# A change to a kernel

A Trainium2 kernel in raw Bass. Each change is traced through the code before it is run; then its result is given, and at the end why.

## The inputs

From the reference program:

~~~python
kernel_name = 'mk_hybrid_d1_jaxref_r4_5c5912'
~~~

The reference program's inputs, by name, type and shape:

~~~text
L0_attn_a_x: float32 [8, 512, 256]
L0_attn_a_W_in: float32 [1024, 256]
L0_attn_a_conv_w: float32 [512, 4]
L0_attn_a_conv_b: float32 [512]
L0_attn_a_W_x: float32 [96, 512]
L0_attn_a_W_dt: float32 [512, 64]
L0_attn_a_b_dt: float32 [512]
L0_attn_a_A_log: float32 [512, 16]
L0_attn_a_D_param: float32 [512]
L0_attn_a_W_out: float32 [256, 512]
L0_attn_b_Wr: float32 [1024, 256]
L0_attn_b_br: float32 [1024]
L0_attn_b_Wk: float32 [1024, 256]
L0_attn_b_bk: float32 [1024]
L0_attn_b_Wv: float32 [1024, 256]
L0_attn_b_bv: float32 [1024]
L0_attn_b_Wo: float32 [256, 1024]
L0_attn_b_bo: float32 [256]
L0_attn_b_time_decay: float32 [1024]
L0_attn_b_U: float32 [1024]
L0_ffn_w_gate: int32 [768, 256]
L0_ffn_w_up: int32 [768, 256]
L0_ffn_w_down: int32 [256, 768]
~~~

## The kernel

This version passes the check below.

~~~python
import numpy as np
import concourse.bass as bass
from concourse import mybir
from contextlib import ExitStack
NSEQ, T, C = 8, 512, 256
DIN, NST, TAPS, RANK = 512, 16, 4, 64
HID = 768
ATT = 1024
P = 128
KC, JD, FM, CT, TT = C // P, DIN // P, HID // P, ATT // P, T // P
EPS_LN = 1e-5
EPS = float(np.exp(-1 / 12))
MIX = (EPS / 2.0, EPS + 0.3 / 11, EPS)
LO, HI = -20.0, 10.0
PC = {}
_at = 0
for _n, _w in (("conv_w", JD * TAPS), ("conv_b", JD), ("b_dt", JD), ("A_log", JD * NST), ("D", JD),
               ("br", CT), ("bk", CT), ("bv", CT), ("decay", CT), ("U", CT)):
    PC[_n] = _at
    _at += _w
NPAR = _at
STEPS = JD // 2 * NST
M_HEAD = ([("m_norm", 0)] + [("m_in", m) for m in range(2 * JD)] + [("m_conv", k) for k in range(TAPS)]
          + [("m_xproj", 0)])
M_DT = [("m_dt", j) for j in range(JD)]
M_SCAN = []
for _jp in range(JD // 2):
    M_SCAN += [("m_step", _jp * NST + n) for n in range(NST)] + [("m_gate", _jp)]
M_POST = [("m_post", 0)]
FFN1 = [("r_norm", 0)] + [("r_up", m) for m in range(FM)] + [("r_down", h) for h in range(2)]
MIXING = [("r_norm", 1), ("r_mix", 0)]
RECEPT = [("r_recept", c) for c in range(CT)]
KV = [("r_kv", c) for c in range(CT)] + [("r_kvlast", 0)] + [("r_wo", h) for h in range(2)]
FFN2 = [("r_norm", 2)] + [("r_up", FM + m) for m in range(FM)] + [("r_down", 2 + h) for h in range(2)]
WEIGHT = {"m_norm": 3, "m_in": 2, "m_conv": 2.5, "m_xproj": 6, "m_dt": 3, "m_step": 3.2, "m_gate": 2.5,
          "r_norm": 3, "r_up": 3.4, "r_down": 5, "r_mix": 5, "r_recept": 1.7, "r_kv": 8, "r_kvlast": 2, "r_wo": 7}
def merged(a, b):
    ta, tb = (sum(WEIGHT[k] for k, _ in x) for x in (a, b))
    out, i, j, da, db = [], 0, 0, 0.0, 0.0
    while i < len(a) or j < len(b):
        if j == len(b) or (i < len(a) and da / ta <= db / tb):
            da += WEIGHT[a[i][0]]
            out.append(a[i])
            i += 1
        else:
            db += WEIGHT[b[j][0]]
            out.append(b[j])
            j += 1
    return out
MAMBA = M_HEAD + M_DT + M_SCAN + M_POST
REST = FFN1 + MIXING + RECEPT + KV + FFN2
BOTH = (merged(FFN1, M_HEAD) + merged(MIXING, M_DT) + merged(RECEPT + KV + FFN2, M_SCAN) + M_POST)
def gate_banks():
    uses, n = {}, 0
    for unit, i in REST:
        if unit == "r_up":
            uses[i] = n
        n += {"r_norm": KC, "r_up": 1, "r_recept": 1, "r_kv": 2}.get(unit, 0)
    return uses
GATE_BANK = gate_banks()
class Signal:
    def __init__(self, sem, per, first=0):
        self.sem, self.per, self.first = sem, per, first
def at(signal, seq, count):
    return seq * signal.per + (signal.first + count)
def hybrid_block(nc, x, w_in, w_x, w_dt, w_out, w_gate, w_up, w_down, w_r, w_k, w_v, w_o, b_o, params,
                 ident_in, steps_left, out):
    f32, bf16, i32 = mybir.dt.float32, mybir.dt.bfloat16, mybir.dt.int32
    ALU, ACT = mybir.AluOpType, mybir.ActivationFunctionType
    x_v = x.rearrange("s (t p) c -> s p t c", p=P)
    out_v = out.rearrange("s (t p) c -> s p t c", p=P)
    with ExitStack() as ctx:
        def sb(name, shape, dt=f32):
            return ctx.enter_context(nc.sbuf_tensor(name, shape, dt))
        def bank(name):
            return ctx.enter_context(nc.psum_tensor(name, [P, T], f32))
        def signal(name, per, first=0):
            return Signal(ctx.enter_context(nc.semaphore(name)), per, first)
        win = sb("win", [P, KC, 2 * DIN])
        wx_dt = sb("wx_dt", [P, JD, RANK])
        wx_bc = sb("wx_bc", [P, JD, 3, 2 * NST])
        wdt = sb("wdt", [RANK, DIN])
        wout = sb("wout", [P, JD, C])
        wgate = sb("wgate", [P, KC, HID])
        wup = sb("wup", [P, KC, HID])
        wdown = sb("wdown", [P, FM, C])
        wr, wk, wv = (sb(n, [P, KC, ATT]) for n in ("wr", "wk", "wv"))
        wo = sb("wo", [P, CT, C])
        bo = sb("bo", [1, C])
        par = sb("par", [P, NPAR])
        neg_a = sb("neg_a", [P, JD * NST])
        neg_w = sb("neg_w", [P, CT])
        ubk = sb("ubk", [P, CT])
        half_br = sb("half_br", [P, CT])
        ident = sb("ident", [P, P])
        select = sb("select", [3 * 2 * NST, 2 * NST, P], bf16)
        t_left = sb("t_left", [P, T])
        ones = sb("ones", [P, P])
        minus_half = sb("minus_half", [P, TT])
        xin = sb("xin", [P, TT, C])
        xnT = sb("xnT", [P, KC, T])
        xs = sb("xs", [P, JD, T + TAPS - 1])
        xc = sb("xc", [P, JD, T])
        sz = sb("sz", [P, JD, T])
        dtx = sb("dtx", [P, JD, T])
        u1 = sb("u1", [P, 2, T])
        dtr = sb("dtr", [RANK, T])
        bcf = u1[0:3 * 2 * NST, 0, :]
        bc3 = sb("bc3", [3 * 2 * NST, T], bf16)
        b_all = sb("b_all", [P, 2, T])
        decay = sb("decay", [P, 4, T])
        bu = sb("bu", [P, 2, T])
        h = sb("h", [P, 3, T])
        hc = sb("hc", [P, 2, T])
        dt = xs[:, :, TAPS - 1:]
        xr = sb("xr", [P, TT, C])
        xT = sb("xT", [P, KC, T + 2])
        mix = sb("mix", [P, 3, KC, T])
        hf = mix[:, :, :, :].rearrange("p a k t -> p (a k) t")
        yr = sb("yr", [P, CT, T])
        kv = sb("kv", [P, 4, T])
        ek, vv, eu, ev = (kv[:, i, :] for i in range(4))
        xnr = kv[:, 0:2, :].rearrange("p a (t c) -> p (a t) c", c=C)
        xout = kv[:, 2:4, :].rearrange("p a (t c) -> p (a t) c", c=C)
        sums = sb("sums", [P, 2, T + 1])
        sg = sums[:, :, 1:]
        num, den, rec = (sb(n, [P, T]) for n in ("num", "den", "rec"))
        stats = {f: sb(f + "_stats", [P, TT, 6]) for f in "mr"}
        moments = {f: sb(f + "_moments", [P, TT, 2]) for f in "mr"}
        var_eps = {f: sb(f + "_var_eps", [P, TT]) for f in "mr"}
        rstd = {f: sb(f + "_rstd", [P, TT]) for f in "mr"}
        ps_m = bank("ps_m")
        ps_c = [bank(f"ps_c{i}") for i in range(2)]
        ps_y = [bank(f"ps_y{i}") for i in range(2)]
        ps_r = [bank(f"ps_r{i}") for i in range(2)]
        ps_v = bank("ps_v")
        weights_in = signal("weights_in", 0)
        par_in = signal("par_in", 0)
        ffn_in = signal("ffn_in", 0)
        pool_const = signal("pool_const", 0)
        setup_act = signal("setup_act", 0)
        setup_dve = signal("setup_dve", 0)
        carried = signal("carried", 0)
        x_loaded = signal("x_loaded", 32)
        out_stored = signal("out_stored", 16, first=16)
        n_stats = {"m": signal("m_stat", TT), "r": signal("r_stat", 3 * TT)}
        n_moments = {"m": signal("m_mom", TT), "r": signal("r_mom", 3 * TT)}
        n_var = {"m": signal("m_var", 1), "r": signal("r_var", 3)}
        n_rstd = {"m": signal("m_rstd_done", 1), "r": signal("r_rstd_done", 3)}
        n_normed = {"m": signal("m_normed", 1), "r": signal("r_normed", 3)}
        n_turned = {"m": signal("m_turned", KC), "r": signal("r_turned", 3 * KC)}
        m_full = signal("m_full", KC + 2 * JD + 2 + JD + STEPS)
        xs_ready = signal("xs_ready", JD)
        sz_ready = signal("sz_ready", JD)
        conv_tap = signal("conv_tap", JD * TAPS)
        xc_ready = signal("xc_ready", JD)
        dtr_ready = signal("dtr_ready", 1)
        bcf_ready = signal("bcf_ready", 1)
        bc_split = signal("bc_split", 5)
        sp_abs = signal("sp_abs", JD)
        sp_relu = signal("sp_relu", JD)
        sp_exp = signal("sp_exp", JD)
        sp_u = signal("sp_u", JD)
        sp_rest = signal("sp_rest", JD)
        sp_sum = signal("sp_sum", JD)
        sp_ln = signal("sp_ln", JD)
        dt_ready = signal("dt_ready", JD)
        dtx_ready = signal("dtx_ready", JD)
        b_ready = signal("b_ready", STEPS)
        decay_ready = signal("decay_ready", 2 * STEPS)
        bu_ready = signal("bu_ready", 2 * STEPS)
        scanned = signal("scanned", 2 * STEPS)
        hc_ready = signal("hc_ready", 2 * STEPS)
        y_added = signal("y_added", 2 * STEPS)
        c_full = signal("c_full", STEPS + 2)
        y_read = signal("y_read", JD)
        gated = signal("gated", JD)
        m_done = signal("m_done", 2)
        r_full = signal("r_full", 3 * KC + 2 * FM + 3 * CT)
        v_full = signal("v_full", 2 * FM + 6)
        v_read = signal("v_read", 2 * FM + 6)
        sg_ready = signal("sg_ready", 2 * FM)
        gate_read = signal("gate_read", FM)
        mix_scaled = signal("mix_scaled", 3 * KC)
        mix_ready = signal("mix_ready", 3 * KC)
        recept_ready = signal("recept_ready", CT)
        kb_ready = signal("kb_ready", CT)
        eu_ready = signal("eu_ready", CT)
        vv_ready = signal("vv_ready", CT)
        k_decayed = signal("k_decayed", CT)
        k_clipped = signal("k_clipped", CT)
        e_ready = signal("e_ready", CT)
        eu_clipped = signal("eu_clipped", CT)
        ev_ready = signal("ev_ready", CT)
        euv_ready = signal("euv_ready", CT)
        den_ready = signal("den_ready", CT)
        e_summed = signal("e_summed", CT)
        ev_summed = signal("ev_summed", CT)
        num_ready = signal("num_ready", CT)
        ln_ready = signal("ln_ready", CT)
        rec_ready = signal("rec_ready", CT)
        newton = signal("newton", 3 * CT)
        wkv_ready = signal("wkv_ready", CT)
        def col(name, i):
            return par[:, PC[name] + i:PC[name] + i + 1]
        def channel_tile(s):
            return 2 * (s // (2 * NST)) + s % 2
        def sequences(engine, run):
            run(MAMBA, 0, None)
            with engine.Fori(0, NSEQ - 1) as b:
                run(BOTH, b + 1, b)
            run(REST, None, NSEQ - 1)
        block = ctx.enter_context(nc.Block())
        @block.sync
        def _(sp):
            sp.sem_inc(out_stored.sem, 16)
            sp.dma_start(xin[:, :, :], x_v[0]).then_inc(x_loaded.sem, 16)
            sp.dma_start(par[:, :], params).then_inc(par_in.sem, 16)
            kp = "(k p) n -> p k n"
            sp.dma_start(ident[:, :], ident_in).then_inc(par_in.sem, 16)
            for dst, src in ((win[:, :, :], w_in.rearrange(kp, p=P)),
                             (wx_dt[:, :, :], w_x[:, 0:RANK].rearrange(kp, p=P)),
                             (wx_bc[:, :, 0, :], w_x[:, RANK:].rearrange(kp, p=P)),
                             (wx_bc[:, :, 1, :], w_x[:, RANK:].rearrange(kp, p=P)),
                             (wx_bc[:, :, 2, :], w_x[:, RANK:].rearrange(kp, p=P)),
                             (wdt[:, :], w_dt),
                             (wout[:, :, :], w_out.rearrange(kp, p=P)),
                             (wr[:, :, :], w_r.rearrange(kp, p=P)),
                             (wk[:, :, :], w_k.rearrange(kp, p=P)),
                             (wv[:, :, :], w_v.rearrange(kp, p=P)),
                             (wo[:, :, :], w_o.rearrange(kp, p=P)),
                             (bo[:, :], b_o)):
                sp.dma_start(dst, src).then_inc(weights_in.sem, 16)
            for dst, src in ((wgate, w_gate), (wup, w_up), (wdown, w_down)):
                sp.dma_start(dst[:, :, :].bitcast(i32), src.rearrange(kp, p=P)).then_inc(ffn_in.sem, 16)
            sp.dma_start(t_left[:, :], steps_left.to_broadcast([P, T])).then_inc(ffn_in.sem, 16)
            def reload(m):
                sp.wait_ge(n_turned["m"].sem, at(n_turned["m"], m, KC))
                sp.dma_start(xin[:, :, :], x_v[m]).then_inc(x_loaded.sem, 16)
            reload(0)
            with sp.Fori(0, NSEQ - 1) as b:
                sp.wait_ge(m_done.sem, at(m_done, b, 2))
                sp.dma_start(xin[:, :, :], x_v[b + 1]).then_inc(x_loaded.sem, 16)
                reload(b + 1)
                sp.wait_ge(v_read.sem, at(v_read, b, v_read.per))
                sp.dma_start(out_v[b], xout).then_inc(out_stored.sem, 16)
            sp.wait_ge(v_read.sem, at(v_read, NSEQ - 1, v_read.per))
            sp.dma_start(out_v[NSEQ - 1], xout).then_inc(out_stored.sem, 16)
            sp.wait_ge(out_stored.sem, at(out_stored, NSEQ - 1, 16))
        @block.gpsimd
        def _(pool):
            pool.memset(select[:, :, :], 0.0).then_inc(pool_const.sem, 1)
            pool.memset(minus_half[:, :], -0.5).then_inc(pool_const.sem, 1)
            pool.memset(ones[:, :], 1.0).then_inc(pool_const.sem, 1)
            pool.memset(xs[:, :, 0:TAPS - 1], 0.0).then_inc(pool_const.sem, 1)
            pool.memset(xT[:, :, 0:1], 0.0).then_inc(pool_const.sem, 1)
            pool.memset(xT[:, :, T + 1:T + 2], 0.0).then_inc(pool_const.sem, 1)
            pool.memset(sums[:, :, 0:1], 0.0).then_inc(pool_const.sem, 1)
            pool.wait_ge(pool_const.sem, 7)
            for part in range(3):
                rows = select[2 * NST * part:2 * NST * (part + 1), :, :]
                pool.affine_select(out=rows, in_=rows, compare_op=ALU.not_equal, fill=1.0, base=0,
                                   pattern=[[-1, 2 * NST], [0, P]], channel_multiplier=1)\
                    .then_inc(pool_const.sem, 1)
            pool.wait_ge(pool_const.sem, 10)
            def norm(f, seq, i):
                pool.wait_ge(n_var[f].sem, at(n_var[f], seq, i + 1))
                pool.tensor_tensor(rstd[f][:, :], var_eps[f][:, :], minus_half[:, :], ALU.pow)\
                    .then_inc(n_rstd[f].sem, 1)
            def run(units, m, r):
                for unit, i in units:
                    if unit == "m_norm":
                        norm("m", m, 0)
                    elif unit == "r_norm":
                        norm("r", r, i)
                    elif unit == "m_dt":
                        pool.wait_ge(dt_ready.sem, at(dt_ready, m, i + 1))
                        pool.tensor_tensor(dtx[:, i, :], dt[:, i, :], xc[:, i, :], ALU.mult)\
                            .then_inc(dtx_ready.sem, 1)
                    elif unit == "m_step":
                        pool.wait_ge(b_ready.sem, at(b_ready, m, i + 1))
                        if i == 0:
                            pool.wait_ge(dtx_ready.sem, at(dtx_ready, m, JD))
                        for s in (2 * i, 2 * i + 1):
                            if s >= 2:
                                pool.wait_ge(scanned.sem, at(scanned, m, s - 1))
                            pool.tensor_tensor(bu[:, s % 2, :], dtx[:, channel_tile(s), :], b_all[:, i % 2, :],
                                               ALU.mult).then_inc(bu_ready.sem, 1)
                    elif unit == "r_mix":
                        pool.wait_ge(n_turned["r"].sem, at(n_turned["r"], r, 2 * KC))
                        pool.sem_inc(carried.sem, 1)
                        for q in range(3):
                            for k in range(KC):
                                pool.tensor_scalar(mix[:, q, k, :], xT[:, k, 0:T], MIX[q], 1.0, ALU.mult, ALU.mult)\
                                    .then_inc(mix_scaled.sem, 1)
                    elif unit == "r_kv":
                        pool.wait_ge(eu_ready.sem, at(eu_ready, r, i + 1))
                        pool.sem_inc(carried.sem, 1)
                        pool.tensor_scalar(eu, eu, float(np.exp(np.float32(HI))), float(np.exp(np.float32(LO))),
                                           ALU.min, ALU.max).then_inc(eu_clipped.sem, 1)
                        pool.wait_ge(vv_ready.sem, at(vv_ready, r, i + 1))
                        pool.wait_ge(eu_clipped.sem, at(eu_clipped, r, i + 1))
                        if i:
                            pool.wait_ge(wkv_ready.sem, at(wkv_ready, r, i))
                        pool.tensor_tensor(num[:, :], eu, vv, ALU.mult).then_inc(euv_ready.sem, 1)
                        pool.wait_ge(e_ready.sem, at(e_ready, r, i + 1))
                        pool.tensor_tensor(ev, ek, vv, ALU.mult).then_inc(ev_ready.sem, 1)
                        pool.wait_ge(e_summed.sem, at(e_summed, r, i + 1))
                        pool.tensor_tensor(den[:, :], sums[:, 0, 0:T], eu, ALU.add).then_inc(den_ready.sem, 1)
            sequences(pool, run)
        @block.scalar
        def _(act):
            act.wait_ge(par_in.sem, 32)
            a0 = PC["A_log"]
            act.activation(neg_a[:, :], par[:, a0:a0 + JD * NST], ACT.Exp).then_inc(setup_act.sem, 1)
            act.wait_ge(pool_const.sem, 7)
            act.wait_ge(setup_dve.sem, 7)
            def turned(f, seq, i, src, full, first, dst):
                for k in range(KC):
                    act.wait_ge(full.sem, at(full, seq, first + k + 1))
                    act.copy(dst[k], src[k][:, :]).then_inc(n_turned[f].sem, 1)
            def reciprocal(r, c):
                act.wait_ge(den_ready.sem, at(den_ready, r, c + 1))
                act.activation(rec[:, :], den[:, :], ACT.Ln).then_inc(ln_ready.sem, 1)
                act.wait_ge(ln_ready.sem, at(ln_ready, r, c + 1))
                act.activation(rec[:, :], rec[:, :], ACT.Exp, scale=-1.0).then_inc(rec_ready.sem, 1)
            def run(units, m, r):
                mf, rf = [0], [0]
                def from_m():
                    mf[0] += 1
                    act.wait_ge(m_full.sem, at(m_full, m, mf[0]))
                    return ps_m
                def from_r():
                    rf[0] += 1
                    act.wait_ge(r_full.sem, at(r_full, r, rf[0]))
                    return ps_r[(rf[0] - 1) % 2]
                for unit, i in units:
                    if unit == "m_norm":
                        for k in range(KC):
                            src = from_m()
                            act.copy(xnT[:, k, :], src[:, :]).then_inc(n_turned["m"].sem, 1)
                    elif unit == "m_in":
                        src = from_m()
                        if i < JD:
                            act.copy(xs[:, i, TAPS - 1:], src[:, :]).then_inc(xs_ready.sem, 1)
                        else:
                            act.activation(sz[:, i - JD, :], src[:, :], ACT.Silu).then_inc(sz_ready.sem, 1)
                    elif unit == "m_xproj":
                        for j in range(JD):
                            act.wait_ge(conv_tap.sem, at(conv_tap, m, JD * (TAPS - 1) + j + 1))
                            act.activation(xc[:, j, :], xc[:, j, :], ACT.Silu).then_inc(xc_ready.sem, 1)
                        src = from_m()
                        act.copy(dtr[:, :], src[0:RANK, :]).then_inc(dtr_ready.sem, 1)
                        src = from_m()
                        act.copy(bcf[:, :], src[0:6 * NST, :]).then_inc(bcf_ready.sem, 1)
                    elif unit == "m_dt":
                        if i == 0:
                            act.preload_act_table_set("natural_log_exp_and_others")
                        src, bias = from_m(), col("b_dt", i)
                        act.activation(dtx[:, i, :], src[:, :], ACT.Abs, bias=bias).then_inc(sp_abs.sem, 1)
                        act.activation(dt[:, i, :], src[:, :], ACT.Relu, bias=bias).then_inc(sp_relu.sem, 1)
                        act.wait_ge(sp_abs.sem, at(sp_abs, m, i + 1))
                        act.activation(dtx[:, i, :], dtx[:, i, :], ACT.Exp, scale=-1.0).then_inc(sp_exp.sem, 1)
                        act.wait_ge(sp_rest.sem, at(sp_rest, m, i + 1))
                        act.activation(u1[:, i % 2, :], u1[:, i % 2, :], ACT.Ln).then_inc(sp_ln.sem, 1)
                    elif unit == "m_step":
                        if i >= 2:
                            act.wait_ge(bu_ready.sem, at(bu_ready, m, 2 * i - 2))
                        src = from_m()
                        act.copy(b_all[:, i % 2, :], src[:, :]).then_inc(b_ready.sem, 1)
                        if i == 0:
                            act.wait_ge(dt_ready.sem, at(dt_ready, m, JD))
                        for s in (2 * i, 2 * i + 1):
                            j, n = channel_tile(s), i % NST
                            if s >= 4:
                                act.wait_ge(scanned.sem, at(scanned, m, s - 3))
                            act.activation(decay[:, s % 4, :], dt[:, j, :], ACT.Exp,
                                           scale=neg_a[:, j * NST + n:j * NST + n + 1]).then_inc(decay_ready.sem, 1)
                    elif unit == "r_norm":
                        for k in range(KC):
                            src = from_r()
                            act.copy(xT[:, k, 1:T + 1], src[:, :]).then_inc(n_turned["r"].sem, 1)
                    elif unit == "r_up":
                        src = from_r()
                        if i % FM >= 2:
                            act.wait_ge(v_read.sem, at(v_read, r, i - 1 + (4 if i >= FM else 0)))
                        if i < FM:
                            act.activation(sg[:, i % 2, :], src[:, :], ACT.Silu).then_inc(sg_ready.sem, 1)
                        else:
                            act.activation(sg[:, i % 2, :], src[:, :], ACT.Tanh, scale=0.5).then_inc(sg_ready.sem, 1)
                    elif unit == "r_recept":
                        src = from_r()
                        act.activation(yr[:, i, :], src[:, :], ACT.Tanh, bias=half_br[:, i:i + 1], scale=0.5)\
                            .then_inc(recept_ready.sem, 1)
                    elif unit == "r_kv":
                        if i == 0:
                            act.preload_act_table_set("natural_log_exp_and_others")
                        src = from_r()
                        if i:
                            act.wait_ge(e_summed.sem, at(e_summed, r, i))
                            act.wait_ge(den_ready.sem, at(den_ready, r, i))
                        else:
                            act.wait_ge(out_stored.sem, at(out_stored, r, 0))
                        act.activation(ek, src[:, :], ACT.Identity, bias=col("bk", i)).then_inc(kb_ready.sem, 1)
                        act.activation(eu, src[:, :], ACT.Exp, bias=ubk[:, i:i + 1]).then_inc(eu_ready.sem, 1)
                        src = from_r()
                        act.activation(vv, src[:, :], ACT.Identity, bias=col("bv", i)).then_inc(vv_ready.sem, 1)
                        if i:
                            reciprocal(r, i - 1)
                        act.wait_ge(k_clipped.sem, at(k_clipped, r, i + 1))
                        act.activation(ek, ek, ACT.Exp).then_inc(e_ready.sem, 1)
                    elif unit == "r_kvlast":
                        reciprocal(r, CT - 1)
            sequences(act, run)
        @block.vector
        def _(dve):
            dve.wait_ge(par_in.sem, 32)
            d0, k0, q0 = PC["decay"], PC["bk"], PC["U"]
            dve.tensor_scalar(neg_w[:, :], par[:, d0:d0 + CT], 0.0, -1.0, ALU.max, ALU.mult)\
                .then_inc(setup_dve.sem, 1)
            dve.tensor_tensor(ubk[:, :], par[:, q0:q0 + CT], par[:, k0:k0 + CT], ALU.add).then_inc(setup_dve.sem, 1)
            r0 = PC["br"]
            dve.tensor_scalar(half_br[:, :], par[:, r0:r0 + CT], 0.5, None, ALU.mult).then_inc(setup_dve.sem, 1)
            dve.wait_ge(setup_act.sem, 1)
            dve.tensor_scalar(neg_a[:, :], neg_a[:, :], -1.0, None, ALU.mult).then_inc(setup_dve.sem, 1)
            dve.wait_ge(ffn_in.sem, 64)
            for w in (wgate, wup, wdown):
                dve.tensor_scalar(w[:, :, :], w[:, :, :].bitcast(i32), float(np.float32(1.0 / 127.0)), None, ALU.mult)\
                    .then_inc(setup_dve.sem, 1)
            dve.wait_ge(pool_const.sem, 7)
            def norm(f, seq, i, src, dst):
                for t in range(TT):
                    dve.bn_stats(stats[f][:, t, :], src[:, t, :]).then_inc(n_stats[f].sem, 1)
                for t in range(TT):
                    dve.wait_ge(n_stats[f].sem, at(n_stats[f], seq, TT * i + t + 1))
                    dve.sem_inc(carried.sem, 1)
                    dve.bn_aggr(moments[f][:, t, :], stats[f][:, t, :]).then_inc(n_moments[f].sem, 1)
                dve.wait_ge(n_moments[f].sem, at(n_moments[f], seq, TT * (i + 1)))
                dve.tensor_scalar(var_eps[f][:, :], moments[f][:, :, 1], EPS_LN, None, ALU.add)\
                    .then_inc(n_var[f].sem, 1)
                dve.wait_ge(n_rstd[f].sem, at(n_rstd[f], seq, i + 1))
                for t in range(TT):
                    last = dve.tensor_scalar(dst[:, t, :], src[:, t, :], moments[f][:, t, 0:1], rstd[f][:, t:t + 1],
                                             ALU.subtract, ALU.mult)
                last.then_inc(n_normed[f].sem, 1)
            def times_c(m, s):
                dve.wait_ge(scanned.sem, at(scanned, m, s + 1))
                dve.wait_ge(c_full.sem, at(c_full, m, s // 2 + 1))
                if s >= 2:
                    dve.wait_ge(y_added.sem, at(y_added, m, s - 1))
                dve.tensor_tensor(hc[:, s % 2, :], h[:, s % 3, :], ps_c[s // 2 % 2][:, :], ALU.mult)\
                    .then_inc(hc_ready.sem, 1)
            def weighted(r, c):
                dve.wait_ge(rec_ready.sem, at(rec_ready, r, c + 1))
                dve.tensor_tensor(den[:, :], den[:, :], rec[:, :], ALU.mult).then_inc(newton.sem, 1)
                dve.wait_ge(newton.sem, at(newton, r, 3 * c + 1))
                dve.scalar_tensor_tensor(den[:, :], den[:, :], 2.0, rec[:, :], ALU.subtract, ALU.mult)\
                    .then_inc(newton.sem, 1)
                dve.wait_ge(num_ready.sem, at(num_ready, r, c + 1))
                dve.wait_ge(newton.sem, at(newton, r, 3 * c + 2))
                dve.scalar_tensor_tensor(num[:, :], den[:, :], -0.5, num[:, :], ALU.mult, ALU.mult)\
                    .then_inc(newton.sem, 1)
                dve.wait_ge(recept_ready.sem, at(recept_ready, r, c + 1))
                dve.wait_ge(newton.sem, at(newton, r, 3 * c + 3))
                dve.scalar_tensor_tensor(yr[:, c, :], yr[:, c, :], 1.0, num[:, :], ALU.add, ALU.mult)\
                    .then_inc(wkv_ready.sem, 1)
            def run(units, m, r):
                vf = [0]
                def from_v():
                    vf[0] += 1
                    dve.wait_ge(v_full.sem, at(v_full, r, vf[0]))
                def add_residual(half, dst):
                    from_v()
                    dve.tensor_tensor(dst[:, 2 * half:2 * half + 2, :].rearrange("p t c -> p (t c)"), ps_v[:, :],
                                      xr[:, 2 * half:2 * half + 2, :].rearrange("p t c -> p (t c)"), ALU.add)\
                        .then_inc(v_read.sem, 1)
                for unit, i in units:
                    if unit == "m_norm":
                        dve.wait_ge(x_loaded.sem, at(x_loaded, m, 16))
                        norm("m", m, 0, xin, xin)
                    elif unit == "m_conv":
                        for j in range(JD):
                            if i == 0:
                                dve.wait_ge(xs_ready.sem, at(xs_ready, m, j + 1))
                                dve.tensor_scalar(xc[:, j, :], xs[:, j, 0:T], col("conv_w", TAPS * j), col("conv_b", j),
                                                  ALU.mult, ALU.add).then_inc(conv_tap.sem, 1)
                            else:
                                dve.wait_ge(conv_tap.sem, at(conv_tap, m, JD * (i - 1) + j + 1))
                                dve.scalar_tensor_tensor(xc[:, j, :], xs[:, j, i:i + T], col("conv_w", TAPS * j + i),
                                                         xc[:, j, :], ALU.mult, ALU.add).then_inc(conv_tap.sem, 1)
                    elif unit == "m_xproj":
                        n2, n4, n6 = 2 * NST, 4 * NST, 6 * NST
                        dve.wait_ge(bcf_ready.sem, at(bcf_ready, m, 1))
                        dve.tensor_copy(bc3[:, :], bcf[:, :]).then_inc(bc_split.sem, 1)
                        dve.wait_ge(bc_split.sem, at(bc_split, m, 1))
                        dve.tensor_tensor(bcf[:, :], bcf[:, :], bc3[:, :], ALU.subtract).then_inc(bc_split.sem, 1)
                        dve.wait_ge(bc_split.sem, at(bc_split, m, 2))
                        dve.tensor_copy(bc3[n2:n4, :], bcf[n2:n4, :]).then_inc(bc_split.sem, 1)
                        dve.tensor_copy(bc3[n4:n6, :], bcf[n4:n6, :]).then_inc(bc_split.sem, 1)
                        dve.wait_ge(bc_split.sem, at(bc_split, m, 4))
                        dve.tensor_tensor(bc3[n4:n6, :], bcf[n4:n6, :], bc3[n4:n6, :], ALU.subtract)\
                            .then_inc(bc_split.sem, 1)
                    elif unit == "m_dt":
                        u = u1[:, i % 2, :]
                        if i == 0:
                            dve.wait_ge(bc_split.sem, at(bc_split, m, 5))
                        dve.wait_ge(sp_exp.sem, at(sp_exp, m, i + 1))
                        dve.tensor_scalar(u, dtx[:, i, :], 1.0, None, ALU.add).then_inc(sp_u.sem, 1)
                        dve.wait_ge(sp_u.sem, at(sp_u, m, i + 1))
                        dve.scalar_tensor_tensor(dtx[:, i, :], u, 1.0, dtx[:, i, :], ALU.subtract, ALU.subtract)\
                            .then_inc(sp_rest.sem, 1)
                        dve.wait_ge(sp_rest.sem, at(sp_rest, m, i + 1))
                        dve.wait_ge(sp_ln.sem, at(sp_ln, m, i + 1))
                        dve.tensor_tensor(u, u, dtx[:, i, :], ALU.subtract).then_inc(sp_sum.sem, 1)
                        dve.wait_ge(sp_sum.sem, at(sp_sum, m, i + 1))
                        dve.wait_ge(sp_relu.sem, at(sp_relu, m, i + 1))
                        dve.tensor_tensor(dt[:, i, :], dt[:, i, :], u, ALU.add).then_inc(dt_ready.sem, 1)
                    elif unit == "m_step":
                        for s in (2 * i, 2 * i + 1):
                            dve.wait_ge(decay_ready.sem, at(decay_ready, m, s + 1))
                            dve.wait_ge(bu_ready.sem, at(bu_ready, m, s + 1))
                            if s >= 3:
                                dve.wait_ge(hc_ready.sem, at(hc_ready, m, s - 2))
                            dve.tensor_tensor_scan(h[:, s % 3, :], decay[:, s % 4, :], bu[:, s % 2, :], 0.0,
                                                   ALU.mult, ALU.add).then_inc(scanned.sem, 1)
                            if s % (2 * NST):
                                times_c(m, s - 1)
                    elif unit == "m_gate":
                        times_c(m, 2 * NST * (i + 1) - 1)
                        for j in (2 * i, 2 * i + 1):
                            dve.wait_ge(y_added.sem, at(y_added, m, 2 * NST * (i + 1) - 1 + j % 2))
                            dve.scalar_tensor_tensor(dtx[:, j, :], xc[:, j, :], col("D", j), ps_y[j % 2][:, :],
                                                     ALU.mult, ALU.add).then_inc(y_read.sem, 1)
                        for j in (2 * i, 2 * i + 1):
                            dve.wait_ge(sz_ready.sem, at(sz_ready, m, j + 1))
                            dve.wait_ge(y_read.sem, at(y_read, m, j + 1))
                            dve.tensor_tensor(dtx[:, j, :], dtx[:, j, :], sz[:, j, :], ALU.mult)\
                                .then_inc(gated.sem, 1)
                    elif unit == "m_post":
                        dve.wait_ge(x_loaded.sem, at(x_loaded, m, 32))
                        for half in range(2):
                            part = slice(2 * half, 2 * half + 2)
                            dve.wait_ge(c_full.sem, at(c_full, m, STEPS + half + 1))
                            dve.tensor_tensor(xr[:, part, :].rearrange("p t c -> p (t c)"), ps_c[half][:, :],
                                              xin[:, part, :].rearrange("p t c -> p (t c)"), ALU.add)\
                                .then_inc(m_done.sem, 1)
                    elif unit == "r_norm":
                        if i == 0:
                            dve.wait_ge(m_done.sem, at(m_done, r, 2))
                        else:
                            dve.wait_ge(v_read.sem, at(v_read, r, vf[0]))
                        norm("r", r, i, xr, xnr)
                    elif unit == "r_up":
                        dve.wait_ge(sg_ready.sem, at(sg_ready, r, i + 1))
                        if i < FM:
                            from_v()
                            dve.tensor_tensor(hf[:, i, :], ps_v[:, :], sg[:, i % 2, :], ALU.mult)\
                                .then_inc(v_read.sem, 1)
                        else:
                            gate = ps_r[GATE_BANK[i] % 2]
                            dve.scalar_tensor_tensor(sg[:, i % 2, :], sg[:, i % 2, :], 1.0, gate[:, :],
                                                     ALU.add, ALU.mult).then_inc(gate_read.sem, 1)
                            dve.wait_ge(gate_read.sem, at(gate_read, r, i - FM + 1))
                            from_v()
                            dve.scalar_tensor_tensor(hf[:, i - FM, :], sg[:, i % 2, :], 0.5, ps_v[:, :],
                                                     ALU.mult, ALU.mult).then_inc(v_read.sem, 1)
                    elif unit == "r_down":
                        add_residual(i % 2, xr if i < 2 else xout)
                    elif unit == "r_wo":
                        add_residual(i, xr)
                    elif unit == "r_mix":
                        for q in range(3):
                            for k in range(KC):
                                dve.wait_ge(mix_scaled.sem, at(mix_scaled, r, KC * q + k + 1))
                                dve.scalar_tensor_tensor(mix[:, q, k, :], xT[:, k, 2:T + 2], 1.0 - MIX[q],
                                                         mix[:, q, k, :], ALU.mult, ALU.add)\
                                    .then_inc(mix_ready.sem, 1)
                    elif unit == "r_kv":
                        dve.wait_ge(kb_ready.sem, at(kb_ready, r, i + 1))
                        dve.scalar_tensor_tensor(ek, t_left[:, :], neg_w[:, i:i + 1], ek, ALU.mult, ALU.add)\
                            .then_inc(k_decayed.sem, 1)
                        dve.wait_ge(k_decayed.sem, at(k_decayed, r, i + 1))
                        dve.tensor_scalar(ek, ek, LO, HI, ALU.max, ALU.min).then_inc(k_clipped.sem, 1)
                        if i:
                            weighted(r, i - 1)
                        dve.wait_ge(e_ready.sem, at(e_ready, r, i + 1))
                        if i:
                            dve.wait_ge(den_ready.sem, at(den_ready, r, i))
                        dve.tensor_tensor_scan(sums[:, 0, 1:], ones[:, 0:1].to_broadcast([P, T]), ek, 0.0, ALU.mult, ALU.add)\
                            .then_inc(e_summed.sem, 1)
                        dve.wait_ge(ev_ready.sem, at(ev_ready, r, i + 1))
                        dve.tensor_tensor_scan(sums[:, 1, 1:], ones[:, 0:1].to_broadcast([P, T]), ev, 0.0, ALU.mult, ALU.add)\
                            .then_inc(ev_summed.sem, 1)
                        dve.wait_ge(ev_summed.sem, at(ev_summed, r, i + 1))
                        dve.wait_ge(euv_ready.sem, at(euv_ready, r, i + 1))
                        dve.tensor_tensor(num[:, :], sums[:, 1, 0:T], num[:, :], ALU.add).then_inc(num_ready.sem, 1)
                    elif unit == "r_kvlast":
                        weighted(r, CT - 1)
            sequences(dve, run)
        @block.tensor
        def _(pe):
            pe.wait_ge(par_in.sem, 32)
            pe.wait_ge(weights_in.sem, 12 * 16)
            pe.wait_ge(pool_const.sem, 10)
            pe.wait_ge(setup_dve.sem, 7)
            def turn(src, k, dst, full):
                for t in range(TT):
                    last = pe.transpose(dst[:, P * t:P * (t + 1)], src[:, t, P * k:P * (k + 1)], ident[:, :])
                last.then_inc(full.sem, 1)
            def project(dst, pairs, full):
                for n, (lhs, rhs) in enumerate(pairs):
                    last = pe.matmul(dst, lhs, rhs, start=n == 0, stop=n == len(pairs) - 1)
                last.then_inc(full.sem, 1)
            def to_tokens(dst, half, acts, weights, tiles, full, bias):
                for t in (2 * half, 2 * half + 1):
                    d = dst[:, C * (t % 2):C * (t % 2 + 1)]
                    if bias:
                        pe.matmul(d, ones[0:1, 0:P], bo[:, :], start=True, stop=False)
                    for k in range(tiles):
                        last = pe.matmul(d, acts[:, k, P * t:P * (t + 1)], weights[:, k, :],
                                         start=k == 0 and not bias, stop=k == tiles - 1)
                last.then_inc(full.sem, 1)
            def run(units, m, r):
                m_freed, r_freed, v_uses = [], [], [0]
                def to_m(freed, count):
                    if m_freed:
                        pe.wait_ge(m_freed[-1][0].sem, at(m_freed[-1][0], m, m_freed[-1][1]))
                    m_freed.append((freed, count))
                    return ps_m
                def to_r(freed, count):
                    if len(r_freed) >= 2:
                        pe.wait_ge(r_freed[-2][0].sem, at(r_freed[-2][0], r, r_freed[-2][1]))
                    r_freed.append((freed, count))
                    return ps_r[(len(r_freed) - 1) % 2]
                def to_v():
                    if v_uses[0]:
                        pe.wait_ge(v_read.sem, at(v_read, r, v_uses[0]))
                    v_uses[0] += 1
                    return ps_v
                def spread(i):
                    n = i % NST
                    pe.matmul(to_m(b_ready, i + 1)[:, :], select[:, n, :], bc3[:, :], start=True, stop=True)\
                        .then_inc(m_full.sem, 1)
                    if i >= 2:
                        pe.wait_ge(hc_ready.sem, at(hc_ready, m, 2 * i - 2))
                    pe.matmul(ps_c[i % 2][:, :], select[:, NST + n, :], bc3[:, :], start=True, stop=True)\
                        .then_inc(c_full.sem, 1)
                def add_y(s):
                    n = s // 2 % NST
                    if n == 0 and s >= 2 * NST:
                        pe.wait_ge(y_read.sem, at(y_read, m, channel_tile(s) - 1))
                    pe.wait_ge(hc_ready.sem, at(hc_ready, m, s + 1))
                    pe.matmul(ps_y[s % 2][:, :], ident[:, :], hc[:, s % 2, :], start=n == 0, stop=n == NST - 1)\
                        .then_inc(y_added.sem, 1)
                for unit, i in units:
                    if unit == "m_norm":
                        pe.wait_ge(n_normed["m"].sem, at(n_normed["m"], m, 1))
                        for k in range(KC):
                            turn(xin, k, to_m(n_turned["m"], k + 1), m_full)
                    elif unit == "m_in":
                        if i == 0:
                            pe.wait_ge(n_turned["m"].sem, at(n_turned["m"], m, KC))
                        dst = to_m(xs_ready, i + 1) if i < JD else to_m(sz_ready, i - JD + 1)
                        project(dst[:, :], [(win[:, k, P * i:P * (i + 1)], xnT[:, k, :]) for k in range(KC)], m_full)
                    elif unit == "m_xproj":
                        pe.wait_ge(xc_ready.sem, at(xc_ready, m, JD))
                        project(to_m(dtr_ready, 1)[0:RANK, :],
                                [(wx_dt[:, j, :], xc[:, j, :]) for j in range(JD)], m_full)
                        project(to_m(bcf_ready, 1)[0:6 * NST, :],
                                [(wx_bc[:, j, :, :].rearrange("p a b -> p (a b)"), xc[:, j, :]) for j in range(JD)],
                                m_full)
                    elif unit == "m_dt":
                        if i == 0:
                            pe.wait_ge(dtr_ready.sem, at(dtr_ready, m, 1))
                        project(to_m(sp_relu, i + 1)[:, :], [(wdt[:, P * i:P * (i + 1)], dtr[:, :])], m_full)
                    elif unit == "m_step":
                        if i == 0:
                            pe.wait_ge(bc_split.sem, at(bc_split, m, 5))
                            spread(0)
                        if i + 1 < STEPS:
                            spread(i + 1)
                        if i % NST:
                            add_y(2 * i - 2)
                            add_y(2 * i - 1)
                    elif unit == "m_gate":
                        add_y(2 * NST * (i + 1) - 2)
                        add_y(2 * NST * (i + 1) - 1)
                    elif unit == "m_post":
                        pe.wait_ge(gated.sem, at(gated, m, JD))
                        for half in range(2):
                            to_tokens(ps_c[half], half, dtx, wout, JD, c_full, False)
                    elif unit == "r_norm":
                        pe.wait_ge(n_normed["r"].sem, at(n_normed["r"], r, i + 1))
                        for k in range(KC):
                            turn(xnr, k, to_r(n_turned["r"], KC * i + k + 1), r_full)
                    elif unit == "r_up":
                        if i % FM == 0:
                            pe.wait_ge(n_turned["r"].sem, at(n_turned["r"], r, KC if i == 0 else 3 * KC))
                        f = i % FM
                        project((to_r(sg_ready, i + 1) if i < FM else to_r(gate_read, i - FM + 1))[:, :],
                                [(wgate[:, k, P * f:P * (f + 1)], xT[:, k, 1:T + 1]) for k in range(KC)], r_full)
                        project(to_v()[:, :],
                                [(wup[:, k, P * f:P * (f + 1)], xT[:, k, 1:T + 1]) for k in range(KC)], v_full)
                    elif unit == "r_down":
                        to_tokens(to_v(), i % 2, hf, wdown, FM, v_full, False)
                    elif unit == "r_recept":
                        if i == 0:
                            pe.wait_ge(mix_ready.sem, at(mix_ready, r, KC))
                        project(to_r(recept_ready, i + 1)[:, :],
                                [(wr[:, k, P * i:P * (i + 1)], mix[:, 0, k, :]) for k in range(KC)], r_full)
                    elif unit == "r_kv":
                        if i == 0:
                            pe.wait_ge(mix_ready.sem, at(mix_ready, r, 3 * KC))
                        project(to_r(eu_ready, i + 1)[:, :],
                                [(wk[:, k, P * i:P * (i + 1)], mix[:, 1, k, :]) for k in range(KC)], r_full)
                        project(to_r(vv_ready, i + 1)[:, :],
                                [(wv[:, k, P * i:P * (i + 1)], mix[:, 2, k, :]) for k in range(KC)], r_full)
                    elif unit == "r_wo":
                        if i == 0:
                            pe.wait_ge(wkv_ready.sem, at(wkv_ready, r, CT))
                        to_tokens(to_v(), i, yr, wo, CT, v_full, True)
            sequences(pe, run)
def kernel(**inputs):
    import concourse.bacc as bacc
    from concourse.bass_utils import run_bass_kernel_spmd
    a = {k.replace("L0_attn_", "").replace("L0_", ""): np.asarray(v) for k, v in inputs.items()}
    def tiles(v, n):
        return v.reshape(n, P, -1).transpose(1, 0, 2).reshape(P, -1)
    params = np.concatenate([tiles(a["a_conv_w"], JD), tiles(a["a_conv_b"], JD), tiles(a["a_b_dt"], JD),
                             tiles(a["a_A_log"], JD), tiles(a["a_D_param"], JD), tiles(a["b_br"], CT),
                             tiles(a["b_bk"], CT), tiles(a["b_bv"], CT), tiles(a["b_time_decay"], CT),
                             tiles(a["b_U"], CT)], axis=1)
    arrays = {"x": a["a_x"], "w_in": a["a_W_in"].T, "w_x": a["a_W_x"].T, "w_dt": a["a_W_dt"].T,
              "w_out": a["a_W_out"].T, "w_gate": a["ffn_w_gate"].T, "w_up": a["ffn_w_up"].T,
              "w_down": a["ffn_w_down"].T, "w_r": a["b_Wr"].T, "w_k": a["b_Wk"].T, "w_v": a["b_Wv"].T,
              "w_o": a["b_Wo"].T, "b_o": a["b_bo"].reshape(1, C), "params": params,
              "ident": np.eye(P, dtype=np.float32),
              "steps_left": np.arange(T - 1, -1, -1, dtype=np.float32).reshape(1, T)}
    arrays = {k: np.ascontiguousarray(v) for k, v in arrays.items()}
    nc = bacc.Bacc("TRN2", target_bir_lowering=False, num_devices=1)
    args = [nc.dram_tensor(f"{k}_dram", v.shape, mybir.dt.from_np(v.dtype), kind="ExternalInput").ap()
            for k, v in arrays.items()]
    out = nc.dram_tensor("out_dram", (NSEQ, T, C), mybir.dt.float32, kind="ExternalOutput").ap()
    hybrid_block(nc, *args, out)
    r = run_bass_kernel_spmd(nc, [{f"{k}_dram": v for k, v in arrays.items()}], core_ids=[0])
    return r.results[0]["out_dram"]
~~~

## The check

Each version is built for the chip and then run in the instruction-level simulator with its race detector on. The run must end, and the outputs must be finite and agree with the reference within bounds. A version can fail by a data race, a semaphore race, a deadlock, NaN or inf, wrong values, a read of memory that it has not written, or a refusal by the build. The simulator fills memory that was never written with NaN and refuses most reads of bytes that still belong to an earlier tile.

## Change 1, to the kernel above

~~~diff
--- before.py
+++ after.py
@@ -98,20 +98,20 @@
         ones = sb("ones", [P, P])
         minus_half = sb("minus_half", [P, TT])
         xin = sb("xin", [P, TT, C])
-        xnT = sb("xnT", [P, KC, T])
         xs = sb("xs", [P, JD, T + TAPS - 1])
         xc = sb("xc", [P, JD, T])
         sz = sb("sz", [P, JD, T])
         dtx = sb("dtx", [P, JD, T])
         u1 = sb("u1", [P, 2, T])
-        dtr = sb("dtr", [RANK, T])
         bcf = u1[0:3 * 2 * NST, 0, :]
         bc3 = sb("bc3", [3 * 2 * NST, T], bf16)
-        b_all = sb("b_all", [P, 2, T])
+        b_all = sb("b_all", [P, 3, T])
         decay = sb("decay", [P, 4, T])
+        xnT = decay[:, 0:KC, :]
+        dtr = b_all[0:RANK, 0, :]
         bu = sb("bu", [P, 2, T])
         h = sb("h", [P, 3, T])
-        hc = sb("hc", [P, 2, T])
+        hc = sb("hc", [P, 4, T])
         dt = xs[:, :, TAPS - 1:]
         xr = sb("xr", [P, TT, C])
         xT = sb("xT", [P, KC, T + 2])
@@ -267,6 +267,13 @@
                 pool.wait_ge(n_var[f].sem, at(n_var[f], seq, i + 1))
                 pool.tensor_tensor(rstd[f][:, :], var_eps[f][:, :], minus_half[:, :], ALU.pow)\
                     .then_inc(n_rstd[f].sem, 1)
+            def inputs(m, i):
+                pool.wait_ge(b_ready.sem, at(b_ready, m, i + 1))
+                for s in (2 * i, 2 * i + 1):
+                    if s >= 2:
+                        pool.wait_ge(scanned.sem, at(scanned, m, s - 1))
+                    pool.tensor_tensor(bu[:, s % 2, :], dtx[:, channel_tile(s), :], b_all[:, i % 3, :],
+                                       ALU.mult).then_inc(bu_ready.sem, 1)
             def run(units, m, r):
                 for unit, i in units:
                     if unit == "m_norm":
@@ -278,14 +285,11 @@
                         pool.tensor_tensor(dtx[:, i, :], dt[:, i, :], xc[:, i, :], ALU.mult)\
                             .then_inc(dtx_ready.sem, 1)
                     elif unit == "m_step":
-                        pool.wait_ge(b_ready.sem, at(b_ready, m, i + 1))
                         if i == 0:
                             pool.wait_ge(dtx_ready.sem, at(dtx_ready, m, JD))
-                        for s in (2 * i, 2 * i + 1):
-                            if s >= 2:
-                                pool.wait_ge(scanned.sem, at(scanned, m, s - 1))
-                            pool.tensor_tensor(bu[:, s % 2, :], dtx[:, channel_tile(s), :], b_all[:, i % 2, :],
-                                               ALU.mult).then_inc(bu_ready.sem, 1)
+                            inputs(m, 0)
+                        if i + 1 < STEPS:
+                            inputs(m, i + 1)
                     elif unit == "r_mix":
                         pool.wait_ge(n_turned["r"].sem, at(n_turned["r"], r, 2 * KC))
                         pool.sem_inc(carried.sem, 1)
@@ -324,6 +328,17 @@
                 act.activation(rec[:, :], den[:, :], ACT.Ln).then_inc(ln_ready.sem, 1)
                 act.wait_ge(ln_ready.sem, at(ln_ready, r, c + 1))
                 act.activation(rec[:, :], rec[:, :], ACT.Exp, scale=-1.0).then_inc(rec_ready.sem, 1)
+            def copy_b(m, i, src):
+                if i >= 3:
+                    act.wait_ge(bu_ready.sem, at(bu_ready, m, 2 * i - 4))
+                act.copy(b_all[:, i % 3, :], src[:, :]).then_inc(b_ready.sem, 1)
+            def exponentials(m, i):
+                for s in (2 * i, 2 * i + 1):
+                    j, n = channel_tile(s), i % NST
+                    if s >= 4:
+                        act.wait_ge(scanned.sem, at(scanned, m, s - 3))
+                    act.activation(decay[:, s % 4, :], dt[:, j, :], ACT.Exp,
+                                   scale=neg_a[:, j * NST + n:j * NST + n + 1]).then_inc(decay_ready.sem, 1)
             def run(units, m, r):
                 mf, rf = [0], [0]
                 def from_m():
@@ -364,18 +379,15 @@
                         act.wait_ge(sp_rest.sem, at(sp_rest, m, i + 1))
                         act.activation(u1[:, i % 2, :], u1[:, i % 2, :], ACT.Ln).then_inc(sp_ln.sem, 1)
                     elif unit == "m_step":
-                        if i >= 2:
-                            act.wait_ge(bu_ready.sem, at(bu_ready, m, 2 * i - 2))
-                        src = from_m()
-                        act.copy(b_all[:, i % 2, :], src[:, :]).then_inc(b_ready.sem, 1)
-                        if i == 0:
+                        if i == 0:
+                            copy_b(m, 0, from_m())
+                            copy_b(m, 1, from_m())
                             act.wait_ge(dt_ready.sem, at(dt_ready, m, JD))
-                        for s in (2 * i, 2 * i + 1):
-                            j, n = channel_tile(s), i % NST
-                            if s >= 4:
-                                act.wait_ge(scanned.sem, at(scanned, m, s - 3))
-                            act.activation(decay[:, s % 4, :], dt[:, j, :], ACT.Exp,
-                                           scale=neg_a[:, j * NST + n:j * NST + n + 1]).then_inc(decay_ready.sem, 1)
+                            exponentials(m, 0)
+                        if i + 2 < STEPS:
+                            copy_b(m, i + 2, from_m())
+                        if i + 1 < STEPS:
+                            exponentials(m, i + 1)
                     elif unit == "r_norm":
                         for k in range(KC):
                             src = from_r()
@@ -446,9 +458,9 @@
             def times_c(m, s):
                 dve.wait_ge(scanned.sem, at(scanned, m, s + 1))
                 dve.wait_ge(c_full.sem, at(c_full, m, s // 2 + 1))
-                if s >= 2:
-                    dve.wait_ge(y_added.sem, at(y_added, m, s - 1))
-                dve.tensor_tensor(hc[:, s % 2, :], h[:, s % 3, :], ps_c[s // 2 % 2][:, :], ALU.mult)\
+                if s >= 4:
+                    dve.wait_ge(y_added.sem, at(y_added, m, s - 3))
+                dve.tensor_tensor(hc[:, s % 4, :], h[:, s % 3, :], ps_c[s // 2 % 2][:, :], ALU.mult)\
                     .then_inc(hc_ready.sem, 1)
             def weighted(r, c):
                 dve.wait_ge(rec_ready.sem, at(rec_ready, r, c + 1))
@@ -637,10 +649,12 @@
                         pe.wait_ge(v_read.sem, at(v_read, r, v_uses[0]))
                     v_uses[0] += 1
                     return ps_v
-                def spread(i):
+                def spread_b(i):
                     n = i % NST
                     pe.matmul(to_m(b_ready, i + 1)[:, :], select[:, n, :], bc3[:, :], start=True, stop=True)\
                         .then_inc(m_full.sem, 1)
+                def spread_c(i):
+                    n = i % NST
                     if i >= 2:
                         pe.wait_ge(hc_ready.sem, at(hc_ready, m, 2 * i - 2))
                     pe.matmul(ps_c[i % 2][:, :], select[:, NST + n, :], bc3[:, :], start=True, stop=True)\
@@ -650,7 +664,7 @@
                     if n == 0 and s >= 2 * NST:
                         pe.wait_ge(y_read.sem, at(y_read, m, channel_tile(s) - 1))
                     pe.wait_ge(hc_ready.sem, at(hc_ready, m, s + 1))
-                    pe.matmul(ps_y[s % 2][:, :], ident[:, :], hc[:, s % 2, :], start=n == 0, stop=n == NST - 1)\
+                    pe.matmul(ps_y[s % 2][:, :], ident[:, :], hc[:, s % 4, :], start=n == 0, stop=n == NST - 1)\
                         .then_inc(y_added.sem, 1)
                 for unit, i in units:
                     if unit == "m_norm":
@@ -676,9 +690,13 @@
                     elif unit == "m_step":
                         if i == 0:
                             pe.wait_ge(bc_split.sem, at(bc_split, m, 5))
-                            spread(0)
+                            spread_b(0)
+                            spread_b(1)
+                            spread_c(0)
+                        if i + 2 < STEPS:
+                            spread_b(i + 2)
                         if i + 1 < STEPS:
-                            spread(i + 1)
+                            spread_c(i + 1)
                         if i % NST:
                             add_y(2 * i - 2)
                             add_y(2 * i - 1)
~~~

### Trace

1. The hunks in order.
   - Buffers: `xnT` becomes `decay[:, 0:KC, :]`, `dtr` becomes `b_all[0:RANK, 0, :]`, `b_all` grows from 2 to 3 slots and `hc` from 2 to 4.
   - Pool: new `inputs(m, i)`; step i now computes `bu` for step i+1, reading `b_all[:, i % 3, :]`.
   - ACT helpers: `copy_b` (slot i % 3, waits `bu_ready` 2i-4) and `exponentials`.
   - ACT `m_step`: copies i+2, then exponentiates i+1.
   - DVE `times_c`: slot s % 4, waits `y_added` s-3.
   - PE: `spread` splits into `spread_b` (ps_m, `m_full`) and `spread_c` (ps_c, `c_full`); `add_y` reads slot s % 4; step i issues `spread_b(i + 2)` and `spread_c(i + 1)`.

2. Space and shapes. One slot is 512 × 4 = 2048 bytes per partition. Removed: `xnT` 4096 and `dtr` 2048. Added: `b_all` 2048 and `hc` 4096. The net is zero. `dtr` keeps 64 partitions from partition 0, matching `wdt`. `xnT[:, k, :]` is a unit-step fp32 row. Both views are defined after their parents and before any use. Each is written by ACT (`m_norm`, `m_xproj`) before PE reads it behind `n_turned` and `dtr_ready`.

3. Does each use of ps_m still pair up? STEPS = 4/2 × 16 = 32. PE issues `spread_b` 0 and 1, then i+2 for i = 0..29: 32 in all. ACT calls `from_m()` for 0, 1, then i+2 for i = 0..29: also 32, in the same order. The period of `m_full`, `KC + 2 * JD + 2 + JD + STEPS`, still fits. `spread_b(i)` calls `to_m(b_ready, i + 1)`, whose wait is on the previous entry: `sp_relu` 4 for i = 0, then `b_ready` i. The bank is thus copied out before each overwrite. `c_full` still counts 32 plus the two of `m_post`.

4. Slots of `b_all`. Copy i overwrites slot i % 3, last read for step i-3 at s = 2i-6 and 2i-5. Count 2i-4 covers exactly those. For i = 3 it is 2, meaning s = 0, 1 are done; for i = 17 it is 30; for i = 31 it is 58, covering s = 57. Pool waits `b_ready` i+1 before reading. The eight Pool cores need no mutual ordering here, since `b_all` and `bu` cross engines behind semaphores whose completion joins all cores.

5. Can `copy_b(0)` destroy `dtr` while `m_dt` still reads it? The copy follows `from_m()` for `spread_b(0)`, which PE issues after all four `m_dt` projections. Matmuls complete in program order as the Trainium skill's TensorE page states, so the `m_full` count proves the readers finished. In the following sequence, ACT writes `dtr` into slot 0, last read by Pool for step 30. That read fed `bu_ready`, DVE's scans, `gated`, PE's `m_post`, and later the `m_full` that ACT awaits. Ordered. Slots 1 and 2, written without a `bu_ready` wait for i = 1, 2, stand behind the same chain.

6. Can `xnT` collide with `decay`? `exponentials(0)` writes slots 0 and 1 after the ACT waits for `m_full` past all eight `m_in` projections, so PE's reads are over. In the other direction, ACT's `m_norm` copy in the next sequence must follow DVE's scans of slots 0 and 1 (s = 60, 61). DVE's gate waits `scanned` 64 through `times_c(63)`. Then `m_norm` on DVE increments `n_normed`, PE transposes behind it, and `m_full` releases ACT. The chain holds even though `m_post` lies between.

7. Slots of `decay`, now produced a step ahead. For s = 4 the wait is `scanned` 1, so scan 0 has finished. For s = 33 it is 30, so scan 29 has finished. For s = 63 it is 60, so scan 59 has finished. Each is exactly s-4. `bu` keeps two slots: s = 2 waits `scanned` 1, and s = 63 waits 62, both covering s-2.

8. Slots of `hc`. `times_c(s)` overwrites the slot of s-4, and `y_added` s-3 is the count after `add_y(s-4)`. s = 4 waits 1; s = 32 waits 29; s = 63 waits 60. At a new sequence s = 0..3 wait for nothing, but the previous gate awaited `y_added` 63 and 64. PE waits `hc_ready` s+1 before reading. `h` has three slots: scan s waits `hc_ready` s-2, which is `times_c(s-3)`.

9. ps_c. `spread_c(i)` waits `hc_ready` 2i-2, covering both multiplies of step i-2 in that bank. For i = 16 it is 30, meaning `times_c(29)`; meanwhile `times_c(30)` and `(31)` read bank 1 while PE writes bank 0. Bank conflict excluded. ps_c 0 and 1 at the next sequence follow `m_done` through `n_normed`, since DVE runs `m_post` before and PE runs the next transposes after.

10. Does running ahead create a cycle? At unit i in the middle:
    - DVE needs `decay_ready` 2i+2 (ACT unit i-1), `bu_ready` 2i+2 (Pool unit i-1), `c_full` i+1 and `y_added` 2i-3 (PE unit i-1).
    - PE needs `b_ready` i+2 (ACT unit i-1) and `hc_ready` 2i (DVE unit i).
    - ACT needs `spread_b(i+2)` (PE unit i, its first instruction), `bu_ready` 2i (Pool unit i-1) and `scanned` 2i (DVE unit i-1).
    - Pool needs `b_ready` i+2 (ACT unit i-1) and `scanned` 2i+2 (DVE unit i).

    DVE depends on earlier units only, and the rest depend on it or on PE. All are acyclic, so interleaved `r_` units, kept in the same order on each engine, add no loop.

11. Unit 0 is special. PE: `spread_b(0)`, then `spread_b(1)` after `b_ready` 1, `spread_c(0)`, then `spread_b(2)` after `b_ready` 2. ACT: two copies, wait `dt_ready` 4, exponentials for s = 0, 1. Pool: `inputs(m, 0)`, then s = 2 waits `scanned` 1. DVE scans 0 and 1, then `times_c(0)` with `c_full` 1. Everything is supplied.

12. The boundary at the gate. PE unit 15 ends with `add_y(28)` and `(29)`; the gate adds 30 and 31; DVE's gate waits `y_added` 31 and 32. DVE rewrites `dtx` tiles 0 and 1, whereas Pool's early `inputs(16)` reads tiles 2 and 3. For tiles 0 and 1, scan 31 shows Pool finished. `add_y(32)` waits `y_read` 1 and `add_y(33)` waits 2 before restarting ps_y. In unit 31 Pool and ACT do nothing, and PE adds s = 60 and 61; the last gate adds 62 and 63. Complete.

13. Removed waits. The old `bu_ready` 2i-2 is replaced by 2i-4 for three slots, and `y_added` s-1 by s-3 for four slots. Both match. The wait for `dtx_ready` 4 still precedes `inputs(m, 0)`, and `dt_ready` 4 still precedes the first exponential.

14. Weighing. No fault was found. The riskiest new access is `copy_b(0)` over `dtr`, closed by `from_m()` waiting on the `m_full` of `spread_b(0)`; next is `xnT` over `decay`, closed by the `n_normed` chain. The arithmetic itself is unchanged. The forecast is that the version should pass.

Verdict before the run: it passes the check (chance of passing: 95 in 100).

### Result

The version passed the check.

## Why change 1 passed

A near version deadlocked:

~~~text
DeadlockException: Deadlock detected!
simulate(): machine quiescent with 10 timeline(s) still parked — deadlock:
  Core 0: PE waits for ACT, ACT waits for PE.
  The program has branches, so an instruction said to be still to come may never run.
  Core 0: PE is stuck at I-5088 (Matmult, kernel.py:642): b_ready (Sem138) is 33 and must be >= 34. ACT I-1385 (TensorCopy, kernel.py:370) adds 1 on each pass of its loop, and ACT is stuck in that loop at I-1392; 31 more instructions would add to it.
[cut]
~~~

From that version to this one (the hunks that bear on the fault; 2 others are left out):

~~~diff
--- before.py
+++ after.py
@@ -325,4 +329,15 @@
                 act.wait_ge(ln_ready.sem, at(ln_ready, r, c + 1))
                 act.activation(rec[:, :], rec[:, :], ACT.Exp, scale=-1.0).then_inc(rec_ready.sem, 1)
+            def copy_b(m, i, src):
+                if i >= 3:
+                    act.wait_ge(bu_ready.sem, at(bu_ready, m, 2 * i - 4))
+                act.copy(b_all[:, i % 3, :], src[:, :]).then_inc(b_ready.sem, 1)
+            def exponentials(m, i):
+                for s in (2 * i, 2 * i + 1):
+                    j, n = channel_tile(s), i % NST
+                    if s >= 4:
+                        act.wait_ge(scanned.sem, at(scanned, m, s - 3))
+                    act.activation(decay[:, s % 4, :], dt[:, j, :], ACT.Exp,
+                                   scale=neg_a[:, j * NST + n:j * NST + n + 1]).then_inc(decay_ready.sem, 1)
             def run(units, m, r):
                 mf, rf = [0], [0]
@@ -365,16 +380,13 @@
                         act.activation(u1[:, i % 2, :], u1[:, i % 2, :], ACT.Ln).then_inc(sp_ln.sem, 1)
                     elif unit == "m_step":
-                        if i >= 3:
-                            act.wait_ge(bu_ready.sem, at(bu_ready, m, 2 * i - 4))
-                        src = from_m()
-                        act.copy(b_all[:, i % 3, :], src[:, :]).then_inc(b_ready.sem, 1)
-                        if i == 0:
+                        if i == 0:
+                            copy_b(m, 0, from_m())
+                            copy_b(m, 1, from_m())
                             act.wait_ge(dt_ready.sem, at(dt_ready, m, JD))
-                        for s in (2 * i, 2 * i + 1):
-                            j, n = channel_tile(s), i % NST
-                            if s >= 4:
-                                act.wait_ge(scanned.sem, at(scanned, m, s - 3))
-                            act.activation(decay[:, s % 4, :], dt[:, j, :], ACT.Exp,
-                                           scale=neg_a[:, j * NST + n:j * NST + n + 1]).then_inc(decay_ready.sem, 1)
+                            exponentials(m, 0)
+                        if i + 2 < STEPS:
+                            copy_b(m, i + 2, from_m())
+                        if i + 1 < STEPS:
+                            exponentials(m, i + 1)
                     elif unit == "r_norm":
                         for k in range(KC):
~~~

The easiest break is PE's longer lead. In unit i, `spread_b(i + 2)` waits through `to_m` for `b_ready` i+2, which is the count after copy i+1. Here ACT makes copy i+1 in unit i-1, and copies 0 and 1 both in unit 0: `copy_b(m, 0, from_m())`, then `copy_b(m, 1, from_m())`. PE's wait is therefore always fed by an ACT unit no later than its own.

The near version's ACT made one copy per unit, so copy 1 belonged to unit 1, while PE needed it in unit 0. The message fits: `b_ready` is 33 and must be 34. With a period of 32 that is the first pass of the loop, m = 1: copy 0 is done, and `spread_b(2)` waits for copy 1. In `BOTH`, `r_` units stand between two steps. ACT I-1392 is likely a wait for an `r_full` that PE would supply only after the blocked matmul; the message does not name that wait. Sequence 0 runs `MAMBA` alone, with no `r_` unit between the steps, and got through.

The deciding rule comes from the code: each engine issues its merged list in order, so a wait may rest only on increments that their engine can reach without passing the waiter. The message confirms the PE and ACT cycle.

On a chip. No chip run of this version is shown, and a pass in the simulator leaves that open.

The trace in hindsight. The forecast was right. Step 10 decided it, with "`b_ready` i+2 (ACT unit i-1)"; step 11 did the same for unit 0 with "two copies". Step 10 is false in one place: "`bu_ready` 2i (Pool unit i-1)". Count 2i is reached by `inputs(m, i - 1)`, which Pool issues in unit i-2 for i of 2 or more, and in unit 0 for i = 1. The error leaves the ordering intact. The result settles the doubt whether interleaved `r_` units add a loop, and finds no race for the simulator in the `xnT` and `dtr` overlays. No step rested on left-out lines.

To carry over. When one engine's software pipeline is moved a step ahead inside a merged unit list, find for each of its waits the unit in which the other engine issues the increment. That unit must not lie behind other work that needs what the waiting engine issues only after that wait.
